# A change to a kernel

A Trainium2 kernel in raw Bass. Each change is traced through the code before it is run; then its result is given, and at the end why.

## The inputs

From the reference program:

~~~python
kernel_name = 'mk_prb_d1_jaxref_r8_01c802'
~~~

The reference program's inputs, by name, type and shape:

~~~text
L0_attn_x: float32 [32, 256, 128]
L0_attn_wq: float32 [128, 1024]
L0_attn_wk: float32 [128, 256]
L0_attn_wv: float32 [128, 256]
L0_attn_wr: float32 [128, 64]
L0_attn_wo: float32 [1024, 128]
L0_ffn_Win: float32 [128, 64]
L0_ffn_bin_: float32 [64]
L0_ffn_W1: float32 [64, 16]
L0_ffn_b1: float32 [64, 16]
L0_ffn_W2: float32 [64, 16]
L0_ffn_b2: float32 [64]
L0_ffn_Wout: float32 [64, 128]
L0_ffn_bout: float32 [128]
~~~

## The kernel

This version passes the check below. Parts that the changes do not touch are left out, as marked.

~~~python
import concourse.bass as bass
from concourse import mybir
from contextlib import ExitStack
import numpy as np
B, N, E = 32, 256, 128
NH, NKV, D, ND = 16, 4, 64, 4
# ... lines 7 to 12 stand in the diff
EPS = 1.0e-5
ROUND = 12582912.0
TURN = 6.283185
C_ID, C_TRI, C_BEFORE, C_FREQ, C_COLS = 0, 128, 256, 384, 385
# ... lines 17 to 25 left out
def routed_attention_block(nc, x, wq, wk, wv, wr, wo, Win, bin_, W1, b1, W2, b2, Wout, bout, consts, out):
# ... lines 27 to 29 left out
    with ctx:
        def sb(name, shape, dt=fp32):
            return ctx.enter_context(nc.sbuf_tensor(name, shape, dt))
        def sem(name):
            return ctx.enter_context(nc.semaphore(name))
        cst = sb("cst", [128, C_COLS])
        ident = cst[:, C_ID:C_ID + 128]
        ident_bf = sb("ident_bf", [128, 128], bf16)
# ... lines 38 to 41 left out
        quarter = sb("quarter", [128, 1])
# ... lines 43 to 49 left out
        wo_sb = sb("wo_sb", [128, HP, E])
        win_sb = sb("win_sb", [128, M])
        wout_sb = sb("wout_sb", [128, NB, E])
        bin_sb = sb("bin_sb", [128, 1])
        b2_sb = sb("b2_sb", [128, 1])
        w1_sb = sb("w1_sb", [128, INNER])
        b1_sb = sb("b1_sb", [128, INNER])
# ... lines 57 to 77 left out
        smax = sb("smax", [128, NB * NH, 1])
        ssum = sb("ssum", [128, NB * NH, 1])
        wslot = sb("wslot", [128, 2, NB, NH, 2])
        pos_bf = sb("pos_bf", [128, NB * NH, 2], bf16)
# ... lines 82 to 88 stand in the diff
        neg_s = sb("neg_s", [128, 2, 3, 512])
        neg_max = sb("neg_max", [128, 2, 4])
        expd = sb("expd", [128, 2, 3, 512])
        total = sb("total", [128, 2, 4])
        recip = sb("recip", [128, 2, 4])
        coef = sb("coef", [128, 2, 4])
        sums = sb("sums", [128, 2, 768])
# ... lines 96 to 102 stand in the diff
        part = sb("part", [128, NB, E])
        res = sb("res", [128, 2, NB, E])
        wk_in = prod[:, 0, 0, 0:NKV * D]
        st = expd[:, 0, 0, 0:B * NB * 6].rearrange("p (t c) -> p t c", c=6)
        def pb(name):
            return ctx.enter_context(nc.psum_tensor(name, [128, 512], fp32))
        p_score = [pb(f"p_score{u}") for u in range(3)]
        p_q, p_k, p_misc, p_pt, p_y = (pb(n) for n in ("p_q", "p_k", "p_misc", "p_pt", "p_y"))
        consts_in, weights_in = sem("consts_in"), sem("weights_in")
        x_all_in, norm_step, std_ready = sem("x_all_in"), sem("norm_step"), sem("std_ready")
        norm_sync, weights_made, consts_made = sem("norm_sync"), sem("weights_made"), sem("consts_made")
        zeroed, stats_read = sem("zeroed"), sem("stats_read")
        x_ln_in = [sem("x_ln_in0"), sem("x_ln_in1")]
        x_res_in = [sem("x_res_in0"), sem("x_res_in1")]
        stored = [sem("stored0"), sem("stored1")]
        xn_made, xnT_mm, xnT_made = sem("xn_made"), sem("xnT_mm"), sem("xnT_made")
        logits_mm, logits_made, sT_made = sem("logits_mm"), sem("logits_made"), sem("sT_made")
        route_step, mem_made, slot_made, slot_exp = sem("route_step"), sem("mem_made"), sem("slot_made"), sem("slot_exp")
        diff_made, wslot_made = sem("diff_made"), sem("wslot_made")
        pos_mm, pos_sel, pos_made = sem("pos_mm"), sem("pos_sel"), sem("pos_made")
        code_mm, code_made = sem("code_mm"), sem("code_made")
        v_mm, v_made = sem("v_mm"), sem("v_made")
        turn_mm, turn_made, whole_made = sem("turn_mm"), sem("turn_made"), sem("whole_made")
        frac_made, abs_made, table_made = sem("frac_made"), sem("abs_made"), sem("table_made")
# ... lines 127 to 132 stand in the diff
        relu_made, g_step = sem("relu_made"), sem("g_step")
        pe_waited, dve_waited = sem("pe_waited"), sem("dve_waited")
        out_mm, out_read, out_made = sem("out_mm"), sem("out_read"), sem("out_made")
        WEIGHT_LOADS = 7 + 6 * NB
        x_tok = x.rearrange("b (n p) e -> p b n e", p=128)
        out_tok = out.rearrange("b (n p) e -> p b n e", p=128)
# ... lines 139 to 145 stand in the diff
            return b * 8 + (16 - 8 * par)
        def body(eng, steps, prologue):
            prologue()
            steps(0, 0, True)
            with eng.Fori(0, (B - 2) // 2) as i:
# ... lines 151 to 160 left out
        def _(sp):
            def load_ln(nb, par):
                wait(sp, xn_made, nb - 1)
                sp.dma_start(x_ln[:, par], x_tok[:, bass.ds(nb, 1)]).then_inc(x_ln_in[par], 16)
            def place(b, hp, par):
                H, r = b * HP + hp, hp % 2
                wait(sp, rot_made, 2 * H + 2)
                wait(sp, score_mm, 6 * H - 6)
                if hp == 0:
                    sp.wait_ge(code_made, 2 * b + 2)
                for h in range(2):
                    sp.dma_start(qk[64 * h:64 * h + 64, r, :, h, :], rot[64 * h:64 * h + 64, r]).then_inc(qk_in[r], 16)
# ... lines 173 to 181 stand in the diff
                sp.dma_start(wk_in, wk).then_inc(weights_in, 16)
                sp.dma_start(wv_sb[:, :], wv).then_inc(weights_in, 16)
                sp.dma_start(wr_sb[:, :], wr).then_inc(weights_in, 16)
                sp.dma_start(wo_sb[:, :, :], wo.rearrange("(h p) e -> p h e", p=128)).then_inc(weights_in, 16)
                sp.dma_start(win_sb[:, :], Win).then_inc(weights_in, 16)
                sp.dma_start(bout_sb[:, :], bout.rearrange("(o e) -> o e", o=1).broadcast_to([128, E])).then_inc(weights_in, 16)
                col = lambda v: v.rearrange("(m o) -> m o", o=1)
                for blk in range(NB):
                    rows = slice(64 * blk, 64 * blk + 64)
                    for dst, src in ((w1_sb, W1), (b1_sb, b1), (w2_sb, W2)):
                        sp.dma_start(dst[rows, :], src).then_inc(weights_in, 16)
                    sp.dma_start(bin_sb[rows, :], col(bin_)).then_inc(weights_in, 16)
                    sp.dma_start(b2_sb[rows, :], col(b2)).then_inc(weights_in, 16)
                load_ln(0, 0)
                sp.dma_start(x_res[:, 0], x_tok[:, 0:1]).then_inc(x_res_in[0], 16)
# ... lines 197 to 208 stand in the diff
                        if more:
# ... lines 210 to 219 stand in the diff
            sp.wait_ge(stored[0], 16 * (B // 2))
            sp.wait_ge(stored[1], 16 * (B // 2))
        @block.tensor
        def _(pe):
# ... lines 224 to 230 stand in the diff
            def logits(nb, par):
                pe.wait_ge(xnT_made, nb + 1)
                for blk in range(NB):
                    mm(p_misc[:, 64 * blk:64 * blk + 64], xnT[:, par, 128 * blk:128 * blk + 128], wr_sb[:, :],
                       start=True, stop=True)
                for blk in range(NB):
                    last = mm(p_misc[64 * blk:64 * blk + 64, 128:256], win_sb[:, :],
                              xnT[:, par, 128 * blk:128 * blk + 128], start=True, stop=True)
                last.then_inc(logits_mm, 1)
# ... lines 240 to 246 stand in the diff
                last.then_inc(v_mm, 1)
            def positions(nb, par):
                pe.wait_ge(mem_made, nb + 1)
                pe.wait_ge(v_made, nb + 1)
                m = mem_bf[:, :, :].rearrange("p (n h) d -> p n (h d)", n=NB)
                mm(p_misc[:, 0:64], before_bf[:, :], m[:, 0], start=True, stop=True)
                mm(p_misc[:, 64:128], ones_bf[:, :], m[:, 0], start=True, stop=False)
                mm(p_misc[:, 64:128], before_bf[:, :], m[:, 1], start=False, stop=True).then_inc(pos_mm, 1)
            def codes(nb, par):
                pe.wait_ge(slot_made, nb + 1)
                pe.wait_ge(pos_sel, nb + 1)
                pe.sem_inc(pe_waited, 1)
                for s in range(2):
                    for blk in range(NB):
# ... lines 261 to 277 stand in the diff
                pe.wait_ge(xnT_made, b + 1)
                wait(pe, q_prod, H)
                mm(p_q[:, 0:256], wq_sb[:, 128 * hp:128 * hp + 128], xnT[:, par], start=True, stop=True)
                mm(p_q[:, 256:512], wq_rot[:, 128 * hp:128 * hp + 128], xnT[:, par], start=True, stop=True).then_inc(q_mm, 1)
                if hp % 2 == 0:
                    wait(pe, k_prod, H)
# ... lines 284 to 287 left out
            def scores(b, g):
# ... lines 289 to 293 left out
                wait(pe, score_neg, 3 * G - 2)
                for s in range(2):
                    last = mm(p_score[0][:, 256 * s:256 * s + 256], q[:, 256 * s:256 * s + 128], key[:, :, 0:128],
                              start=True, stop=True)
                last.then_inc(score_mm, 1)
                for s in range(2):
                    wait(pe, score_neg, 3 * G - 1 + s)
                    mm(p_score[1 + s][:, :], q[:, 256 * s + 128:256 * s + 256], key, start=True, stop=True).then_inc(score_mm, 1)
            def transpose_probs(b, g):
                G = b * NH + g
                pe.wait_ge(probs_made, G + 1)
                wait(pe, pt_made, G)
                for j in range(3):
                    last = nc.tensor.transpose(p_pt[:, 128 * j:128 * j + 128], probs[:, g % 2, 128 * j:128 * j + 128], ident)
                last.then_inc(pt_mm, 1)
            def mix_values(b, g, par):
                G, h, kv = b * NH + g, g % 2, g // (NH // NKV)
                pe.wait_ge(pt_made, G + 1)
                pe.wait_ge(v_made, b + 1)
                if h == 0:
                    wait(pe, yT_made, b * HP + g // 2)
# ... lines 315 to 331 stand in the diff
                pe.wait_ge(weights_in, 16 * WEIGHT_LOADS)
                pe.wait_ge(weights_made, 5)
                transpose_x(0, 0)
                logits(0, 0)
# ... lines 336 to 349 stand in the diff
                    if there:
                        transpose_probs(lb, g)
                    lb, g, there = lagged(b, k, 4)
                    if there:
                        mix_values(lb, g, par if k >= 4 else 1 - par)
                    if k < NH and k % 2 == 1:
                        hp = (k + 3) // 2
                        if hp < HP:
                            project(b, hp, par)
                        elif more:
                            project(b + 1, hp - HP, 1 - par)
                    if more and k == 0:
# ... lines 362 to 378 stand in the diff
            def keep_xT(nb, par):
                act.wait_ge(xnT_mm, nb + 1)
                wait(act, q_mm, HP * (nb - 1))
                fn(xnT[:, par], p_misc[:, 0:256], ACT.Copy).then_inc(xnT_made, 1)
            def keep_logits(nb):
                act.wait_ge(logits_mm, nb + 1)
                wait(act, wslot_made, nb)
                wait(act, relu_made, INNER * nb)
                fn(lg[:, :, :].rearrange("p a d -> p (a d)"), p_misc[:, 0:128], ACT.Copy).then_inc(logits_made, 1)
                fn(sT[:, :], p_misc[:, 128:256], ACT.Identity, bias=bin_sb[:, 0:1]).then_inc(sT_made, 1)
            def keep_values(nb, par):
                act.wait_ge(v_mm, nb + 1)
                wait(act, y_mm, NH * (nb - 1))
                fn(v_sb[:, par].rearrange("p n d -> p (n d)"), p_misc[:, :], ACT.Copy).then_inc(v_made, 1)
            def slot_exps(nb):
                act.wait_ge(diff_made, nb + 1)
                wait(act, wslot_made, nb)
                fn(se[:, :, :], sv[:, :, :], ACT.Exp).then_inc(slot_exp, 1)
            def keep_codes(nb, par):
                act.wait_ge(code_mm, nb + 1)
                for r in range(2):
# ... lines 400 to 415 stand in the diff
                    wait(act, g_step, INNER * nb + j - 3)
                    fn(hT[:, j % 4], sT[:, :], ACT.Relu, bias=b1_sb[:, j:j + 1], scale=w1_sb[:, j:j + 1]).then_inc(relu_made, 1)
            def exps(b, g):
                G, r = b * NH + g, g % 2
                act.wait_ge(score_neg, 3 * G + 1)
                wait(act, slots_added, 2 * G - 3)
                wait(act, probs_made, G - 1)
                for s in range(2):
                    last = fn(expd[:, r, 0, 256 * s:256 * s + 256], neg_s[:, r, 0, 256 * s:256 * s + 256], ACT.Exp,
                              bias=neg_max[:, r, s:s + 1], scale=-1.0, accum_out=total[:, r, s:s + 1])
                last.then_inc(exp_made, 1)
                wait(act, slots_added, 2 * G - 2)
                for s in range(2):
                    act.wait_ge(score_neg, 3 * G + 2 + s)
                    fn(expd[:, r, 1 + s, :], neg_s[:, r, 1 + s, :], ACT.Exp, bias=neg_max[:, r, 2 + s:3 + s], scale=-1.0,
                       accum_out=total[:, r, 2 + s:3 + s]).then_inc(exp_made, 1)
            def keep_probsT(b, g):
                G = b * NH + g
# ... lines 434 to 444 stand in the diff
                keep_xT(0, 0)
                keep_logits(0)
# ... lines 447 to 460 stand in the diff
                    lb, g, there = lagged(b, k, 3)
                    if there:
# ... lines 463 to 487 stand in the diff
            tt, ts, stt = nc.vector.tensor_tensor, nc.vector.tensor_scalar, nc.vector.scalar_tensor_tensor
            lgv = lg[:, :, :]
            def norm(nb, par):
                dve.wait_ge(x_ln_in[par], loads_of(nb, par))
                wait(dve, xnT_mm, nb)
                for blk in range(NB):
                    t = nb * NB + blk
                    last = ts(xn[:, blk, :], x_ln[:, par, blk, :], mean[:, bass.ds(t, 1)], rstd[:, bass.ds(t, 1)],
                              ALU.subtract, ALU.mult)
# ... lines 497 to 503 stand in the diff
                    dve.wait_ge(route_step, nb * STEPS + count[0])
                if part == 0:
                    dve.wait_ge(logits_made, nb + 1)
                    wait(dve, pos_mm, nb)
                    wait(dve, code_mm, nb)
                    l = lambda a, b_: lgv[:, :, a:b_]
                    tt(ge0[:, :, :], l(0, 1).broadcast_to([128, NB * NH, 3]), l(1, 4), ALU.is_ge)
# ... lines 511 to 513 left out
                    tt(win[:, :, 1:2], ge1[:, :, 0:1], ge1[:, :, 1:2], ALU.add)
                    step(tt(win[:, :, 2:4], ge0[:, :, 1:3], ge1[:, :, :], ALU.add))
                    tt(win[:, :, 0:1], win[:, :, 0:1], ge0[:, :, 2:3], ALU.add)
                    tt(win[:, :, 1:2], win[:, :, 1:2], ge0[:, :, 0:1], ALU.subtract)
                    tt(win[:, :, 2:3], win[:, :, 2:3], ge2[:, :, :], ALU.subtract)
                    step(tt(win[:, :, 3:4], win[:, :, 3:4], ge2[:, :, :], ALU.add))
                    for n, (op, bound) in enumerate(((ALU.is_ge, 2.0), (ALU.is_ge, 1.0), (ALU.is_le, 0.0), (ALU.is_le, 1.0))):
# ... lines 521 to 526 stand in the diff
                    step(tt(slot[:, 0, :, 2:3], mem[:, :, 2:3], low[:, :, :], ALU.is_gt))
                    step(tt(slot[:, 1], mem[:, :, :], slot[:, 0], ALU.subtract))
                    ins = tt(sel[:, :, 0, :], slot[:, 0], lgv, ALU.mult)
                    ins.then_inc(slot_made, 1)
                    step(tt(sel[:, :, 1, :], slot[:, 1], lgv, ALU.mult))
                    step(nc.vector.tensor_reduce(sv[:, :, :], sel[:, :, :, :], AX.X, ALU.add))
                    step(tt(smax[:, :, :], sv[:, :, 0:1], sv[:, :, 1:2], ALU.max))
                    assert count[0] == 10
                    tt(sv[:, :, :], sv[:, :, :], smax[:, :, :].broadcast_to([128, NB * NH, 2]), ALU.subtract).then_inc(diff_made, 1)
                else:
# ... lines 537 to 540 left out
                    tt(w, se[:, :, :], ssum[:, :, :].broadcast_to([128, NB * NH, 2]), ALU.mult).then_inc(wslot_made, 1)
                    dve.wait_ge(pos_mm, nb + 1)
                    pos = p_misc[:, 0:128].rearrange("p (a d) -> p a d", d=ND)
                    tt(sel[:, :, 0, :], pos, slot[:, 0], ALU.mult)
                    tt(sel[:, :, 1, :], pos, slot[:, 1], ALU.mult).then_inc(pos_sel, 1)
# ... lines 546 to 562 stand in the diff
                    wait(dve, rot_made, 2 * H - 1 + what)
                    for c in range(2):
                        last = tt(prod[:, what, c].rearrange("p (s i) -> p s i", s=2),
                                  bank[:, 256 * c:256 * c + 256].rearrange("p (o i) -> p o i", o=1).broadcast_to([128, 2, N]),
                                  table[:, c], ALU.mult)
                    last.then_inc(prod_done, 1)
            def negate(b, g):
# ... lines 570 to 572 left out
                wait(dve, exp_made, 3 * G - 5)
                dve.sem_inc(dve_waited, 1)
                for s in range(2):
                    cols = slice(256 * s, 256 * s + 256)
                    last = ttr(out=neg_s[:, r, 0, cols], in0=p_score[0][:, cols], in1=causal0[:, :, :].rearrange("p t j -> p (t j)"),
                               scale=-SCALE, scalar=3.0e38, op0=ALU.add, op1=ALU.min, accum_out=neg_max[:, r, s:s + 1])
                last.then_inc(score_neg, 1)
                for s in range(2):
                    dve.wait_ge(score_mm, 3 * G + 2 + s)
                    wait(dve, exp_made, 3 * G - 4 + s)
                    dve.sem_inc(dve_waited, 1)
                    ttr(out=neg_s[:, r, 1 + s, :], in0=p_score[1 + s][:, :], in1=causal1[:, :, :].rearrange("p t j -> p (t j)"),
                        scale=-SCALE, scalar=3.0e38, op0=ALU.add, op1=ALU.min,
                        accum_out=neg_max[:, r, 2 + s:3 + s]).then_inc(score_neg, 1)
            def combine(b, g, par):
# ... lines 588 to 591 left out
                tt(coef[:, r].rearrange("p (n s) -> p n s", n=NB), wslot[:, par, :, g, :],
                   recip[:, r].rearrange("p (n s) -> p n s", n=NB), ALU.mult).then_inc(coef_step, 1)
                dve.wait_ge(coef_step, 4 * G + 2)
                dve.wait_ge(slots_added, 2 * G + 2)
                wait(dve, pt_mm, G - 1)
                p0, p1 = probs[:, r, 0:128], probs[:, r, 128:384]
                ts(p0, sums[:, r, 0:128], coef[:, r, 0:1], None, ALU.mult).then_inc(coef_step, 1)
                ts(p1, sums[:, r, 256:512], coef[:, r, 2:3], None, ALU.mult).then_inc(coef_step, 1)
                dve.wait_ge(coef_step, 4 * G + 3)
                stt(p0, sums[:, r, 128:256], coef[:, r, 1:2], p0, ALU.mult, ALU.add)
                dve.wait_ge(coef_step, 4 * G + 4)
                stt(p1, sums[:, r, 512:768], coef[:, r, 3:4], p1, ALU.mult, ALU.add).then_inc(probs_made, 1)
            def gate(nb, par, js):
# ... lines 605 to 617 stand in the diff
                for blk in range(NB):
                    last = tt(res[:, par, blk, :], part[:, blk, :], bout_sb[:, :], ALU.add)
                last.then_inc(out_made, 1)
            def prologue():
                dve.wait_ge(consts_in, 16)
                for dst, src in ((ident_bf, ident), (before_bf, cst[:, C_BEFORE:C_BEFORE + 128])):
                    nc.vector.tensor_copy(dst[:, :], src).then_inc(consts_made, 1)
                nc.vector.memset(ones_bf[:, :], 1.0).then_inc(consts_made, 1)
                nc.vector.memset(quarter[:, :], float(np.pi / 2))
                nc.vector.memset(eps[:, :], EPS)
                nc.vector.memset(causal1[:, :, 0:128], 0.0)
                nc.vector.memset(slot[:, :, :, :], 0.0)
                tri = cst[:, C_TRI:C_TRI + 128]
                for t in range(2):
# ... lines 632 to 638 stand in the diff
                        nc.vector.bn_stats(st[:, bass.ds(tile, 1), :].rearrange("p a b -> p (a b)"),
                                           stage[:, bass.ds(tile * 128, 128)]).then_inc(stats_read, 1)
                dve.wait_ge(stats_read, B * NB)
# ... lines 642 to 653 left out
                ts(vb[:, :], va[:, :], 1.0 / E, None, ALU.mult).then_inc(norm_sync, 1)
# ... lines 655 to 658 left out
                step(tt(vb[:, :], rstd[:, :], rstd[:, :], ALU.mult))
                step(tt(vb[:, :], vb[:, :], va[:, :], ALU.mult))
                step(ts(vb[:, :], vb[:, :], -0.5, 1.5, ALU.mult, ALU.add))
                step(tt(rstd[:, :], rstd[:, :], vb[:, :], ALU.mult))
# ... lines 663 to 674 stand in the diff
                for k in range(NH + (0 if more else 2)):
                    if k < NH:
                        negate(b, k)
# ... lines 678 to 715 stand in the diff
                for what, prod_done in enumerate((q_prod, k_prod)):
                    pool.wait_ge(prod_done, H + 1)
                    tt(rot[:, r, what], prod[:, what, 0], prod[:, what, 1], ALU.add).then_inc(rot_made, 1)
            def add_slots(b, g):
                G, r = b * NH + g, g % 2
                pool.wait_ge(exp_made, 3 * G + 1)
                wait(pool, probs_made, G - 1)
                e = expd[:, r, 0].rearrange("p (s t j) -> p s t j", s=2, t=2)
                tt(sums[:, r, 0:256].rearrange("p (s j) -> p s j", s=2), e[:, :, 0], e[:, :, 1], ALU.add).then_inc(slots_added, 1)
                pool.wait_ge(exp_made, 3 * G + 3)
                tt(sums[:, r, 256:768].rearrange("p (s j) -> p s j", s=2), expd[:, r, 1:3, 0:256], expd[:, r, 1:3, 256:512],
                   ALU.add).then_inc(slots_added, 1)
            def prologue():
                nc.gpsimd.memset(wout_sb[:, :, :], 0.0).then_inc(zeroed, 1)
                nc.gpsimd.memset(qk[:, :, :, :, :], 0.0).then_inc(zeroed, 1)
                pool.wait_ge(weights_in, 16 * WEIGHT_LOADS)
                halves = lambda t: t.rearrange("p (h c f) -> p h c f", c=2, f=F)
                q_from, q_to = halves(wq_sb[:, :]), halves(wq_rot[:, :])
                nc.gpsimd.tensor_scalar(q_to[:, :, 0], q_from[:, :, 1], -1.0, None, ALU.mult).then_inc(weights_made, 1)
                nc.gpsimd.tensor_copy(q_to[:, :, 1], q_from[:, :, 0]).then_inc(weights_made, 1)
                k_from = halves(wk_in)
                both = lambda v: v.rearrange("p h (o f) -> p h o f", o=1).broadcast_to([128, NKV, 2, v.shape[-1]])
# ... lines 738 to 745 stand in the diff
                    lb, g, there = lagged(b, k, 1)
                    if there:
                        add_slots(lb, g)
                    if k < NH and k % 2 == 0:
                        hp = (k + 2) // 2
                        if hp < HP:
# ... lines 752 to 760 stand in the diff
def kernel(**inputs):
    import numpy as _np
    import concourse.bacc as _bacc
# ... lines 764 to 777 left out
~~~

## The check

Each version is built for the chip and then run in the instruction-level simulator with its race detector on. The run must end, and the outputs must be finite and agree with the reference within bounds. A version can fail by a data race, a semaphore race, a deadlock, NaN or inf, wrong values, a read of memory that it has not written, or a refusal by the build. The simulator fills memory that was never written with NaN and refuses most reads of bytes that still belong to an earlier tile.

## Change 1, to the kernel above

~~~diff
--- before.py
+++ after.py
@@ -7,6 +7,8 @@
 HP = NH // 2
 NB = N // 128
 F = D // 2
+GH = 128 // F
+NG = NH // GH
 M, INNER = 64, 16
 SCALE = float(D) ** -0.5
 BIG = 1.0e9
@@ -82,7 +84,8 @@
         code = sb("code", [64, 2, 2, 2 * N])
         turns = sb("turns", [128, 2, 2 * N])
         whole = sb("whole", [128, 2, 2 * N])
-        cs = sb("cs", [128, 2, HP, 2, 2 * N])
+        cs = sb("cs", [128, 2, NG, 2, 2 * N])
+        pair_cs = sb("pair_cs", [128, 2, 2, 2 * N])
         prod = sb("prod", [128, 2, 2, 2 * N])
         rot = sb("rot", [128, 2, 2, 2 * N])
         qk = sb("qk", [128, 2, 2, 2, 2 * N])
@@ -96,7 +99,7 @@
         probs = sb("probs", [128, 2, 384])
         probsT = sb("probsT", [128, 2, 384])
         v_sb = sb("v_sb", [128, 2, NB, NKV * D])
-        yT = sb("yT", [128, HP, N])
+        yT = sb("yT", [128, 2, HP, N])
         sT = sb("sT", [128, 128])
         hT = sb("hT", [128, 4, 128])
         gT = sb("gT", [128, 2, 128])
@@ -127,6 +130,7 @@
         q_mm, k_mm, q_prod, k_prod = sem("q_mm"), sem("k_mm"), sem("q_prod"), sem("k_prod")
         rot_made = sem("rot_made")
         qk_in = [sem("qk_in0"), sem("qk_in1")]
+        pair_cs_in = [sem("pair_cs_in0"), sem("pair_cs_in1")]
         score_mm, score_neg, exp_made, slots_added = sem("score_mm"), sem("score_neg"), sem("exp_made"), sem("slots_added")
         coef_step, probs_made, pt_mm, pt_made = sem("coef_step"), sem("probs_made"), sem("pt_mm"), sem("pt_made")
         y_mm, yT_made = sem("y_mm"), sem("yT_made")
@@ -139,7 +143,6 @@
         def wait(eng, s, value):
             if not (isinstance(value, int) and value <= 0):
                 eng.wait_ge(s, value)
-        TURNS = {7: (0,), 8: (1, 2), 9: (3, 4), 10: (5, 6), 11: (7,)}
         def first(b):
             return isinstance(b, int) and b == 0
         def loads_of(b, par):
@@ -173,9 +176,19 @@
                     head = 2 * hp + h
                     c0 = 64 - 64 * h
                     sp.dma_start(qk[c0:c0 + ND, r, :, h, :], code[ND * head:ND * head + ND, par]).then_inc(qk_in[r], 16)
+            def replicate(b, hp, par):
+                H, r = b * HP + hp, hp % 2
+                sp.wait_ge(table_made, 4 * b + (2 if hp < GH // 2 else 4))
+                wait(sp, q_prod, H - 1)
+                wait(sp, k_prod, H - 1)
+                for h in range(2):
+                    rows = cs[64 * (hp % 2) + F * h:64 * (hp % 2) + F * h + F, par, hp // 2]
+                    for half in range(2):
+                        to = 64 * h + F * half
+                        sp.dma_start(pair_cs[to:to + F, r], rows).then_inc(pair_cs_in[r], 16)
             def prologue():
                 sp.dma_start(cst[:, :], consts).then_inc(consts_in, 16)
-                stage = cs[:, 1].rearrange("p a b c -> p (a b c)").rearrange("p (t n e) -> p t n e", t=B, n=NB)
+                stage = cs[:, :, :, :, :].rearrange("p q a b c -> p (q a b c)").rearrange("p (t n e) -> p t n e", t=B, n=NB)
                 for q in range(4):
                     sp.dma_start(stage[:, 8 * q:8 * q + 8], x_tok[:, 8 * q:8 * q + 8]).then_inc(x_all_in, 16)
                 sp.dma_start(wq_sb[:, :], wq).then_inc(weights_in, 16)
@@ -197,12 +210,24 @@
                 sp.wait_ge(zeroed, 2)
                 for blk in range(NB):
                     sp.dma_start(wout_sb[64 * blk:64 * blk + 64, blk, :], Wout).then_inc(weights_in, 16)
+                replicate(0, 0, 0)
+                replicate(0, 1, 0)
                 place(0, 0, 0)
             def steps(b, par, more):
                 for k in range(NH):
                     if k == 0 and more:
                         load_ln(b + 1, 1 - par)
-                    if k == 7:
+                    if k % 2 == 0 and k < NH - 2:
+                        place(b, k // 2 + 1, par)
+                    if k == NH - 2 and more:
+                        place(b + 1, 0, 1 - par)
+                    if k % 2 == 0:
+                        hp = k // 2 + 2
+                        if hp < HP:
+                            replicate(b, hp, par)
+                        elif more:
+                            replicate(b + 1, hp - HP, 1 - par)
+                    if k == NH - 1:
                         if not first(b):
                             sp.wait_ge(out_made, b)
                             sp.dma_start(out_tok[:, bass.ds(b - 1, 1)], res[:, 1 - par]).then_inc(stored[1 - par], 16)
@@ -210,10 +235,6 @@
                             if not first(b):
                                 sp.wait_ge(stored[1 - par], loads_of(b - 1, 1 - par))
                             sp.dma_start(x_res[:, 1 - par], x_tok[:, bass.ds(b + 1, 1)]).then_inc(x_res_in[1 - par], 16)
-                    if k % 2 == 0 and k < NH - 2:
-                        place(b, k // 2 + 1, par)
-                    if k == NH - 2 and more:
-                        place(b + 1, 0, 1 - par)
             body(sp, steps, prologue)
             sp.wait_ge(out_made, B)
             sp.dma_start(out_tok[:, B - 1:B], res[:, (B - 1) % 2]).then_inc(stored[(B - 1) % 2], 16)
@@ -224,7 +245,7 @@
             mm = nc.tensor.matmul
             def transpose_x(nb, par):
                 pe.wait_ge(xn_made, nb + 1)
-                wait(pe, turn_made, HP * nb)
+                wait(pe, out_read, nb - 2)
                 for blk in range(NB):
                     last = nc.tensor.transpose(p_misc[:, 128 * blk:128 * blk + 128], xn[:, blk, :], ident)
                 last.then_inc(xnT_mm, 1)
@@ -240,7 +261,6 @@
             def values(nb, par):
                 pe.wait_ge(logits_made, nb + 1)
                 pe.wait_ge(sT_made, nb + 1)
-                wait(pe, out_read, nb - 1)
                 for blk in range(NB):
                     last = mm(p_misc[:, 256 * blk:256 * blk + 256], xnT[:, par, 128 * blk:128 * blk + 128],
                               wv_sb[:, :], start=True, stop=True)
@@ -261,17 +281,17 @@
                         at = 256 * s + 128 * blk
                         last = nc.tensor.transpose(p_misc[0:64, at:at + 128], slot[:, s, NH * blk:NH * blk + NH, :].rearrange("p h d -> p (h d)"), ident)
                 last.then_inc(code_mm, 1)
-            def turn(nb, hp):
-                if hp == 0:
+            def turn(nb, t):
+                if t == 0:
                     pe.wait_ge(pos_made, nb + 1)
                     pe.wait_ge(code_made, 2 * nb + 2)
-                wait(pe, turn_made, HP * nb + hp)
+                wait(pe, turn_made, NG * nb + t)
                 for s in range(2):
                     for blk in range(NB):
                         at = 256 * s + 128 * blk
-                        for h in range(2):
-                            one = pos_bf[:, NH * blk + 2 * hp + h, s:s + 1].broadcast_to([128, D])
-                            last = mm(p_misc[64 * h:64 * h + 64, at:at + 128], one, ident_bf[:, :], start=True, stop=True)
+                        for h in range(GH):
+                            one = pos_bf[:, NH * blk + GH * t + h, s:s + 1].broadcast_to([128, F])
+                            last = mm(p_misc[F * h:F * h + F, at:at + 128], one, ident_bf[:, :], start=True, stop=True)
                 last.then_inc(turn_mm, 1)
             def project(b, hp, par):
                 H = b * HP + hp
@@ -315,17 +335,13 @@
                 rows, vs = slice(64 * h, 64 * h + 64), slice(D * kv, D * kv + D)
                 mm(p_y[rows, 0:256], v_sb[:, par, 0, vs], probsT[:, g % 2, 0:256], start=True, stop=False)
                 mm(p_y[rows, 128:256], v_sb[:, par, 1, vs], probsT[:, g % 2, 256:384], start=False, stop=True).then_inc(y_mm, 1)
-            def project_out(b, par, *bank_read):
-                for s, value in bank_read:
-                    pe.wait_ge(s, value)
+            def project_out(b, par, blk):
                 pe.wait_ge(yT_made, HP * b + HP)
                 pe.wait_ge(g_step, INNER * (b + 1))
-                for blk in range(NB):
-                    o = p_misc[:, 128 * blk:128 * blk + 128]
-                    for hp in range(HP):
-                        mm(o, yT[:, hp, 128 * blk:128 * blk + 128], wo_sb[:, hp, :], start=(hp == 0), stop=False)
-                    last = mm(o, gT[:, par, :], wout_sb[:, blk, :], start=False, stop=True)
-                last.then_inc(out_mm, 1)
+                o = p_misc[:, 128 * blk:128 * blk + 128]
+                for hp in range(HP):
+                    mm(o, yT[:, par, hp, 128 * blk:128 * blk + 128], wo_sb[:, hp, :], start=(hp == 0), stop=False)
+                mm(o, gT[:, par, :], wout_sb[:, blk, :], start=False, stop=True).then_inc(out_mm, 1)
             def prologue():
                 pe.wait_ge(consts_in, 16)
                 pe.wait_ge(consts_made, 3)
@@ -336,14 +352,12 @@
                 values(0, 0)
                 positions(0, 0)
                 codes(0, 0)
-                for hp in range(HP):
-                    turn(0, hp)
+                for t in range(NG):
+                    turn(0, t)
                 project(0, 0, 0)
                 project(0, 1, 0)
             def steps(b, par, more):
                 for k in range(NH + (0 if more else 4)):
-                    if more and 7 <= k < 11:
-                        turn(b + 1, 2 * (k - 7))
                     if k < NH:
                         scores(b, k)
                     lb, g, there = lagged(b, k, 3)
@@ -362,17 +376,26 @@
                         transpose_x(b + 1, 1 - par)
                     if more and k == 1:
                         logits(b + 1, 1 - par)
-                    if k == 4 and not first(b):
-                        project_out(b - 1, 1 - par, *(((logits_made, b + 2), (sT_made, b + 2)) if more else ((turn_made, HP * B),)))
+                    if more and k == 2:
+                        values(b + 1, 1 - par)
+                    if more and k == 3:
+                        positions(b + 1, 1 - par)
                     if more and k == 5:
-                        values(b + 1, 1 - par)
-                        positions(b + 1, 1 - par)
-                    if more and k == 6:
                         codes(b + 1, 1 - par)
-                    if more and 7 <= k < 11:
-                        turn(b + 1, 2 * (k - 7) + 1)
+                    if more and 6 <= k < 6 + NG:
+                        turn(b + 1, k - 6)
+                    if k == 11 and not first(b):
+                        if more:
+                            pe.wait_ge(turn_made, NG * (b + 2))
+                        else:
+                            pe.wait_ge(out_read, b - 1)
+                        project_out(b - 1, 1 - par, 0)
+                    if k == 12 and not first(b):
+                        project_out(b - 1, 1 - par, 1)
             body(pe, steps, prologue)
-            project_out(B - 1, (B - 1) % 2, (out_read, B - 1))
+            pe.wait_ge(out_read, B - 1)
+            for blk in range(NB):
+                project_out(B - 1, (B - 1) % 2, blk)
         @block.scalar
         def _(act):
             fn = nc.scalar.activation
@@ -400,16 +423,17 @@
                     wait(act, qk_in[r], 64 * (HP // 2) * (nb - 1))
                 fn(code[:, par, 0, :], p_misc[0:64, :], ACT.Copy, scale=-1.0, bias=1.0).then_inc(code_made, 1)
                 fn(code[:, par, 1, :], p_misc[0:64, :], ACT.Copy, scale=-BIG).then_inc(code_made, 1)
-            def keep_turns(nb, hp):
-                act.wait_ge(turn_mm, HP * nb + hp + 1)
-                wait(act, frac_made, HP * nb + hp - 1)
-                fn(turns[:, hp % 2], p_misc[:, :], ACT.Copy, scale=cst[:, C_FREQ:C_FREQ + 1]).then_inc(turn_made, 1)
+            def keep_turns(nb, t):
+                act.wait_ge(turn_mm, NG * nb + t + 1)
+                wait(act, frac_made, NG * nb + t - 1)
+                fn(turns[:, t % 2], p_misc[:, :], ACT.Copy, scale=cst[:, C_FREQ:C_FREQ + 1]).then_inc(turn_made, 1)
             def trig(nb, par):
-                act.wait_ge(abs_made, HP * (nb + 1))
-                act.wait_ge(frac_made, HP * (nb + 1))
-                cos, sin = cs[:, par, :, 0, :], cs[:, par, :, 1, :]
-                fn(cos, cos, ACT.Sin, bias=quarter[:, 0:1], scale=-TURN).then_inc(table_made, 1)
-                fn(sin, sin, ACT.Sin, scale=TURN).then_inc(table_made, 1)
+                for groups in (slice(0, 1), slice(1, NG)):
+                    if groups.start == 0:
+                        act.wait_ge(abs_made, NG * (nb + 1))
+                    cos, sin = cs[:, par, groups, 0, :], cs[:, par, groups, 1, :]
+                    fn(cos, cos, ACT.Sin, bias=quarter[:, 0:1], scale=-TURN).then_inc(table_made, 1)
+                    fn(sin, sin, ACT.Sin, scale=TURN).then_inc(table_made, 1)
             def relus(nb, js):
                 for j in js:
                     act.wait_ge(sT_made, nb + 1)
@@ -434,11 +458,11 @@
                 act.wait_ge(pt_mm, G + 1)
                 wait(act, y_mm, G - 1)
                 fn(probsT[:, g % 2], p_pt[:, 0:384], ACT.Copy).then_inc(pt_made, 1)
-            def keep_yT(b, hp):
+            def keep_yT(b, hp, par):
                 act.wait_ge(y_mm, 2 * (b * HP + hp) + 2)
                 if hp == 0:
-                    wait(act, out_mm, b)
-                fn(yT[:, hp], p_y[:, 0:256], ACT.Copy).then_inc(yT_made, 1)
+                    wait(act, out_mm, NB * (b - 1))
+                fn(yT[:, par, hp], p_y[:, 0:256], ACT.Copy).then_inc(yT_made, 1)
             def prologue():
                 act.wait_ge(norm_sync, 1)
                 fn(vc[:, :], vb[:, :], ACT.Sqrt, bias=eps[:, 0:1]).then_inc(std_ready, 1)
@@ -447,14 +471,16 @@
                 keep_values(0, 0)
                 slot_exps(0)
                 keep_codes(0, 0)
-                for hp in range(HP):
-                    keep_turns(0, hp)
+                for t in range(NG):
+                    keep_turns(0, t)
                 trig(0, 0)
                 relus(0, range(INNER))
             def steps(b, par, more):
                 for k in range(NH + (0 if more else 4)):
-                    if more and 7 <= k < 11:
-                        keep_turns(b + 1, 2 * (k - 7))
+                    if more and k == 4:
+                        slot_exps(b + 1)
+                    if more and k == 12:
+                        trig(b + 1, 1 - par)
                     lb, g, there = lagged(b, k, 1)
                     if there:
                         exps(lb, g)
@@ -463,25 +489,21 @@
                         keep_probsT(lb, g)
                     lb, g, there = lagged(b, k, 4)
                     if there and g % 2 == 1:
-                        keep_yT(lb, g // 2)
+                        keep_yT(lb, g // 2, par if k >= 4 else 1 - par)
                     if not more:
                         continue
                     if k == 0:
                         keep_xT(b + 1, 1 - par)
                     if k == 1:
                         keep_logits(b + 1)
+                    if k == 2:
+                        keep_values(b + 1, 1 - par)
                     if k == 5:
-                        keep_values(b + 1, 1 - par)
-                        slot_exps(b + 1)
-                    if k == 6:
                         keep_codes(b + 1, 1 - par)
-                    if 7 <= k < 11:
-                        keep_turns(b + 1, 2 * (k - 7) + 1)
-                    if k == 12:
-                        trig(b + 1, 1 - par)
-                    if k in (2, 3, 4, 8):
-                        j = (2, 3, 4, 8).index(k)
-                        relus(b + 1, range(4 * j, 4 * j + 4))
+                    if 6 <= k < 6 + NG:
+                        keep_turns(b + 1, k - 6)
+                    if 2 <= k < 2 + INNER // 2:
+                        relus(b + 1, range(2 * (k - 2), 2 * (k - 2) + 2))
             body(act, steps, prologue)
         @block.vector
         def _(dve):
@@ -497,7 +519,7 @@
                 last.then_inc(xn_made, 1)
             def route(nb, par, part):
                 STEPS = 12
-                count = [0 if part == 0 else 10]
+                count = [(0, 4, 10)[part]]
                 def step(ins):
                     count[0] += 1
                     ins.then_inc(route_step, 1)
@@ -521,6 +543,7 @@
                         last = ts(mem[:, :, n:n + 1], win[:, :, n:n + 1], bound, None, op)
                     step(last)
                     nc.vector.tensor_copy(mem_bf[:, :, :], mem[:, :, :]).then_inc(mem_made, 1)
+                elif part == 1:
                     nc.vector.tensor_copy(slot[:, 0, :, 0:1], mem[:, :, 0:1])
                     tt(slot[:, 0, :, 1:2], mem[:, :, 1:2], mem[:, :, 0:1], ALU.is_gt)
                     step(tt(low[:, :, :], mem[:, :, 0:1], mem[:, :, 1:2], ALU.add))
@@ -546,17 +569,17 @@
                     dve.wait_ge(pos_sel, nb + 1)
                     with nc.allow_low_precision(reason="positions are integers below 256, exact in bf16"):
                         nc.vector.tensor_reduce(pos_bf[:, :, :], sel[:, :, :, :], AX.X, ALU.add).then_inc(pos_made, 1)
-            def rounds(nb, hp):
-                dve.wait_ge(turn_made, HP * nb + hp + 1)
-                wait(dve, frac_made, HP * nb + hp - 1)
-                ts(whole[:, hp % 2], turns[:, hp % 2], ROUND, -ROUND, ALU.add, ALU.add).then_inc(whole_made, 1)
-            def absolutes(nb, par, hp):
-                dve.wait_ge(frac_made, HP * nb + hp + 1)
-                stt(cs[:, par, hp, 0, :], cs[:, par, hp, 1, :], -1.0, cs[:, par, hp, 1, :], ALU.mult, ALU.max).then_inc(abs_made, 1)
-            def rotate(b, hp, par):
+            def rounds(nb, t):
+                dve.wait_ge(turn_made, NG * nb + t + 1)
+                wait(dve, frac_made, NG * nb + t - 1)
+                ts(whole[:, t % 2], turns[:, t % 2], ROUND, -ROUND, ALU.add, ALU.add).then_inc(whole_made, 1)
+            def absolutes(nb, par, t):
+                dve.wait_ge(frac_made, NG * nb + t + 1)
+                stt(cs[:, par, t, 0, :], cs[:, par, t, 1, :], -1.0, cs[:, par, t, 1, :], ALU.mult, ALU.max).then_inc(abs_made, 1)
+            def rotate(b, hp):
                 H = b * HP + hp
-                dve.wait_ge(table_made, 2 * b + 2)
-                table = cs[:, par, hp].rearrange("p c (s i) -> p c s i", s=2)
+                dve.wait_ge(pair_cs_in[hp % 2], 64 * (b * (HP // 2) + hp // 2 + 1))
+                table = pair_cs[:, hp % 2].rearrange("p c (s i) -> p c s i", s=2)
                 for what, (bank, mm_done, n, prod_done) in enumerate(((p_q, q_mm, H + 1, q_prod),
                                                                       (p_k, k_mm, b * (HP // 2) + hp // 2 + 1, k_prod))):
                     dve.wait_ge(mm_done, n)
@@ -605,13 +628,13 @@
                 for j in js:
                     dve.wait_ge(relu_made, INNER * nb + j + 1)
                     if j == 0:
-                        wait(dve, out_mm, nb - 1)
+                        wait(dve, out_mm, NB * (nb - 1))
                         ts(gT[:, par], hT[:, 0], w2_sb[:, 0:1], b2_sb[:, 0:1], ALU.mult, ALU.add).then_inc(g_step, 1)
                     else:
                         dve.wait_ge(g_step, INNER * nb + j)
                         stt(gT[:, par], hT[:, j % 4], w2_sb[:, j:j + 1], gT[:, par], ALU.mult, ALU.add).then_inc(g_step, 1)
             def finish(b, par):
-                dve.wait_ge(out_mm, b + 1)
+                dve.wait_ge(out_mm, NB * (b + 1))
                 dve.wait_ge(x_res_in[par], loads_of(b, par))
                 tt(part[:, :, :], p_misc[:, 0:256].rearrange("p (n e) -> p n e", n=NB), x_res[:, par], ALU.add).then_inc(out_read, 1)
                 dve.wait_ge(out_read, b + 1)
@@ -632,7 +655,7 @@
                     nc.vector.tensor_copy(causal0[:, t], tri)
                     nc.vector.tensor_copy(causal1[:, t, 128:256], tri)
                 dve.wait_ge(x_all_in, 64)
-                stage = cs[:, 1].rearrange("p a b c -> p (a b c)")
+                stage = cs[:, :, :, :, :].rearrange("p q a b c -> p (q a b c)")
                 with dve.Fori(0, B * NB // 8) as i:
                     for t in range(8):
                         tile = i * 8 + t
@@ -663,12 +686,13 @@
                 norm(0, 0)
                 route(0, 0, 0)
                 route(0, 0, 1)
-                for hp in range(HP):
-                    rounds(0, hp)
-                    if hp >= 1:
-                        absolutes(0, 0, hp - 1)
-                absolutes(0, 0, HP - 1)
-                rotate(0, 0, 0)
+                route(0, 0, 2)
+                for t in range(NG):
+                    rounds(0, t)
+                    if t >= 1:
+                        absolutes(0, 0, t - 1)
+                absolutes(0, 0, NG - 1)
+                rotate(0, 0)
                 dve.wait_ge(weights_in, 16 * WEIGHT_LOADS)
                 gate(0, 0, range(INNER))
             def steps(b, par, more):
@@ -678,38 +702,35 @@
                     if k < NH and k % 2 == 0:
                         hp = (k + 2) // 2
                         if hp < HP:
-                            rotate(b, hp, par)
+                            rotate(b, hp)
                         elif more:
-                            rotate(b + 1, 0, 1 - par)
+                            rotate(b + 1, 0)
                     lb, g, there = lagged(b, k, 2)
                     if there:
                         combine(lb, g, par if k >= 2 else 1 - par)
-                    if k == 5 and not first(b):
+                    if k == 13 and not first(b):
                         finish(b - 1, 1 - par)
                     if not more:
                         continue
                     if k == 0:
                         norm(b + 1, 1 - par)
-                    if k == 1:
-                        route(b + 1, 1 - par, 0)
-                    if k == 6:
-                        route(b + 1, 1 - par, 1)
-                    for hp in TURNS.get(k - 1, ()):
-                        absolutes(b + 1, 1 - par, hp)
-                    for hp in TURNS.get(k, ()):
-                        rounds(b + 1, hp)
-                    if k in (3, 4, 5, 9):
-                        j = (3, 4, 5, 9).index(k)
-                        gate(b + 1, 1 - par, range(4 * j, 4 * j + 4))
+                    if 2 <= k < 5:
+                        route(b + 1, 1 - par, k - 2)
+                    if 8 <= k < 8 + NG:
+                        absolutes(b + 1, 1 - par, k - 8)
+                    if 7 <= k < 7 + NG:
+                        rounds(b + 1, k - 7)
+                    if 3 <= k < 3 + INNER // 2:
+                        gate(b + 1, 1 - par, range(2 * (k - 3), 2 * (k - 3) + 2))
             body(dve, steps, prologue)
             finish(B - 1, (B - 1) % 2)
         @block.gpsimd
         def _(pool):
             tt = nc.gpsimd.tensor_tensor
-            def part_turns(nb, par, hp):
-                pool.wait_ge(whole_made, HP * nb + hp + 1)
+            def part_turns(nb, par, t):
+                pool.wait_ge(whole_made, NG * nb + t + 1)
                 wait(pool, k_prod, HP * (nb - 1))
-                tt(cs[:, par, hp, 1, :], turns[:, hp % 2], whole[:, hp % 2], ALU.subtract).then_inc(frac_made, 1)
+                tt(cs[:, par, t, 1, :], turns[:, t % 2], whole[:, t % 2], ALU.subtract).then_inc(frac_made, 1)
             def add_rotated(b, hp):
                 H, r = b * HP + hp, hp % 2
                 wait(pool, qk_in[r], 64 * (b * (HP // 2) + hp // 2))
@@ -738,8 +759,8 @@
                 nc.gpsimd.tensor_copy(wk_two[:, :, :, :], both(wk_in.rearrange("p (h d) -> p h d", h=NKV))).then_inc(weights_made, 1)
                 nc.gpsimd.tensor_scalar(wk_rot[:, :, :, 0:F], both(k_from[:, :, 1]), -1.0, None, ALU.mult).then_inc(weights_made, 1)
                 nc.gpsimd.tensor_copy(wk_rot[:, :, :, F:D], both(k_from[:, :, 0])).then_inc(weights_made, 1)
-                for hp in range(HP):
-                    part_turns(0, 0, hp)
+                for t in range(NG):
+                    part_turns(0, 0, t)
                 add_rotated(0, 0)
             def steps(b, par, more):
                 for k in range(NH + (0 if more else 1)):
@@ -752,9 +773,8 @@
                             add_rotated(b, hp)
                         elif more:
                             add_rotated(b + 1, 0)
-                    if more:
-                        for hp in TURNS.get(k, ()):
-                            part_turns(b + 1, 1 - par, hp)
+                    if more and 7 <= k < 7 + NG:
+                        part_turns(b + 1, 1 - par, k - 7)
             body(pool, steps, prologue)
 _INS = ["L0_attn_x", "L0_attn_wq", "L0_attn_wk", "L0_attn_wv", "L0_attn_wr", "L0_attn_wo", "L0_ffn_Win", "L0_ffn_bin_",
         "L0_ffn_W1", "L0_ffn_b1", "L0_ffn_W2", "L0_ffn_b2", "L0_ffn_Wout", "L0_ffn_bout"]
~~~

### Trace

1. Hunks in order.
- Constants: GH = 128//32 = 4, NG = 4.
- SBUF: `cs` becomes [128,2,NG,2,512]; `pair_cs` is new; `yT` gains a parity dimension. Semaphores `pair_cs_in[0/1]` are new, and TURNS is removed.
- SP: `replicate` copies `cs` to `pair_cs`; `stage` now spans all of `cs`; the x_res load and the store move to k=15.
- PE: `transpose_x` waits on out_read; `values` loses a wait; `turn` handles four heads; `project_out` is split per blk and moved from k=4 to k=11 and 12.
- ACT: keep_turns, trig (two halves, four increments), keep_yT and the relu schedule.
- DVE: route in three parts, rounds/absolutes per t, rotate reading `pair_cs`, gate waits and schedule, finish at k=13.
- Pool: part_turns per t at k=7..10.

2. Space and staging. `cs` was 2·8·2·512·4 = 64 KiB per partition and is now 32 KiB. `pair_cs` adds 8 KiB and `yT` adds 8 KiB, so use falls by 16 KiB. `stage` needs 32·2·128·4 = 32 KiB, exactly all of `cs`. The first write over it is Pool's part_turns(0,0,0), behind whole_made, which DVE raises after `dve.wait_ge(stats_read, B * NB)`. That closes the reuse.

3. Is `turn` legal with `p_misc[F * h:F * h + F, ...]`? The outputs start at 0, 32, 64 and 96 with 32 columns each. The Trainium skill's TensorE page names these column tile starts. Each write is a complete single-matmul group, so no accumulation is lost. Legal.

4. Who fills `pair_cs` before rotate? For H = 8b+hp, four DMAs of 16 give 64 on `pair_cs_in[hp%2]`, and rotate waits for 64·(4b+hp//2+1). For hp=0, b=0 that is 64; for hp=7, b=31 it is 64·128 = 8192. Source rows 64·(hp%2)+32h of group hp//2 match `GH * t + h`. Reuse waits q_prod and k_prod ≥ H-1, meaning rotate of H-2 is finished, so the DMAs of H and of H-2 never share a semaphore in flight. The full increment is awaited, as the skill's DMA page asks.

5. Could `trig` without its frac_made wait read early? `absolutes` waits `frac_made, NG * nb + t + 1` on DVE before raising abs_made. ACT waits for abs_made 4(nb+1), so Pool's sine writes precede it through DVE. For b=0 the wait is 4, then table_made reaches 2 and 4; for nb=31 it ends at 128. The replicate thresholds 4b+2 and 4b+4 agree. Closed.

6. `p_misc`, the removed waits. transpose_x(1) skips `out_read` (-1), though keep_turns(0,3) read the bank. PE also waits xn_made ≥ 2; DVE raises it in norm(1), after rounds(0,3) waited turn_made 4. For nb=2 the same chain passes through rounds(1,3). For later nb, out_read nb-2 covers finish(nb-3). Values wait for both logits reads, positions for v_made, codes for pos_sel, and turn for code_made. project_out(b-1,0) waits turn_made 4(b+2). The bank is ordered.

7. `yT` reuse. keep_yT(b,0) waits out_mm 2(b-1), which project_out of b-2 supplies and which has the same parity. For b=2 this is 2, raised in iteration 1 at k=12; keep_yT(2,0) runs in iteration 2. The count fits.

8. `gT` reuse: does the same delay suit gate? The wait is
`wait(dve, out_mm, NB * (nb - 1))` at j=0,
and the caller is `if 3 <= k < 3 + INNER // 2: gate(b + 1, ...)`. So in iteration b at k=3, nb = b+1 and the value is 2b. The sources of out_mm are project_out(b-1,·,0) at `k == 11` and project_out(b-1,·,1) at `k == 12` of the same iteration b, each raising by 1.
- b=0: the value is 0, an int, so no wait is emitted.
- b=1, first Fori trip: out_mm must reach 2, but no project_out ran in iteration 0 because of `not first(b)`. The count is 0 when DVE reaches k=3.
- b=15 would need 30, with 28 present at k=3; the same pattern holds until the last iteration, where `more` is false.

9. Can PE reach k=12 while DVE sits at k=3 of b=1? DVE has issued negate(1,3), so score_neg reaches 3·20 = 60. PE at k=4 runs scores(1,4), G=20, needing 58, 59 and 60: satisfied. At k=5, G=21 needs `score_neg, 3 * G - 2` = 61. Only negate(1,4) at DVE k=4 raises it, behind the gate wait in DVE's queue. PE, whose matmuls keep program order, cannot get past to k=11. The cycle is DVE gate → out_mm 2 → PE k=12 → score_neg 61 → DVE k=4. The previous placement at k=4 needed only score_neg up to 60, which explains why the old one could proceed.

10. Could another path break the cycle? out_mm has no other increment, and no other engine raises score_neg. The first trip therefore cannot escape.

11. Remaining places. SP at k=12 waits for trig at ACT k=12, which needs DVE k=11; rotate(b+1,0) at DVE k=14 follows it, so no cycle exists there. The store at k=15 waits out_made b from finish at k=13; this is consistent. Route counts start at 0, 4 and 10, and `assert count[0] == 10` holds after six steps from 4.

12. Weighing: the new copies, tables and bank sharing come out ordered. The gate wait for 2b against a project_out moved to k=11 and 12 forms a cycle on every schedule in the first loop trip, before any output beyond the early ones. The forecast is that the run hangs.

Verdict before the run: it deadlocks (chance of passing: 3 in 100).

### Result

The version deadlocked.

~~~text
DeadlockException: Deadlock detected!
simulate(): machine quiescent with 17 timeline(s) still parked — deadlock:
  Core 0: DVE waits for PE, PE waits for DVE.
  The program has branches, so an instruction said to be still to come may never run.
  Core 0: DVE is stuck at I-6051 (TensorScalarPtr, kernel.py:632): out_mm (Sem164) is 0 and must be >= 2. PE I-1736 (Matmult, kernel.py:344) would add 1, but comes 193 instructions after I-1427, where PE is stuck; 7 more instructions would add to it.
  Core 0: PE is stuck at I-1427 (Matmult, kernel.py:316): score_neg (Sem151) is 60 and must be >= 61. DVE I-10025 (ISA, kernel.py:600) adds 1 on each pass of its loop, and DVE is stuck in that loop at I-6051; 143 more instructions would add to it.
  Core 0: ACT is stuck at I-3443 (Activation, kernel.py:441): g_step (Sem161) is 32 
~~~

## Trying a fix

Steps 8 and 9 found this fault: DVE's wait for `out_mm` >= 2 is the one at `j == 0` in `gate`, and PE's wait for `score_neg` 61 stands ahead of `project_out`. The two slots of `gT` must hold three blocks, so the running sum needs its own tile.

~~~diff
--- before.py
+++ after.py
@@ -104,4 +104,5 @@
         hT = sb("hT", [128, 4, 128])
         gT = sb("gT", [128, 2, 128])
+        gsum = sb("gsum", [128, 128])
         part = sb("part", [128, NB, E])
         res = sb("res", [128, 2, NB, E])
@@ -629,9 +630,12 @@
                     dve.wait_ge(relu_made, INNER * nb + j + 1)
                     if j == 0:
-                        wait(dve, out_mm, NB * (nb - 1))
-                        ts(gT[:, par], hT[:, 0], w2_sb[:, 0:1], b2_sb[:, 0:1], ALU.mult, ALU.add).then_inc(g_step, 1)
+                        wait(dve, g_step, INNER * nb)
+                        ts(gsum[:, :], hT[:, 0], w2_sb[:, 0:1], b2_sb[:, 0:1], ALU.mult, ALU.add).then_inc(g_step, 1)
                     else:
                         dve.wait_ge(g_step, INNER * nb + j)
-                        stt(gT[:, par], hT[:, j % 4], w2_sb[:, j:j + 1], gT[:, par], ALU.mult, ALU.add).then_inc(g_step, 1)
+                        if j == INNER - 1:
+                            wait(dve, out_mm, NB * (nb - 1))
+                        into = gT[:, par] if j == INNER - 1 else gsum[:, :]
+                        stt(into, hT[:, j % 4], w2_sb[:, j:j + 1], gsum[:, :], ALU.mult, ALU.add).then_inc(g_step, 1)
             def finish(b, par):
                 dve.wait_ge(out_mm, NB * (b + 1))
@@ -722,5 +726,7 @@
                         rounds(b + 1, k - 7)
                     if 3 <= k < 3 + INNER // 2:
-                        gate(b + 1, 1 - par, range(2 * (k - 3), 2 * (k - 3) + 2))
+                        gate(b + 1, 1 - par, range(2 * (k - 3), min(2 * (k - 3) + 2, INNER - 1)))
+                    if k == 13:
+                        gate(b + 1, 1 - par, (INNER - 1,))
             body(dve, steps, prologue)
             finish(B - 1, (B - 1) % 2)
~~~

Terms 0 to 14 now build in `gsum` without waiting for PE. Term 15 writes `gT` at k=13, behind `finish(b - 1)`, which already waits for the same `out_mm` count 2b. The next `relus` needs that term's `g_step` only at j=3 of the following iteration. `gsum` costs 512 bytes per partition, against 16 KiB freed. The main risk is a second fault in the new copies or bank sharing that the hang hid. Chance of passing: 82 in 100.

The patched version passed the check.

The pass confirms that the cycle is gone and that the `gT` hunks together keep the outputs right; the patched version was not run on a chip. It cures the fault: term 15 still waits for `project_out` to finish with its slot. Terms 0 to 14 no longer wait for `out_mm`, but "without waiting for PE" goes too far: through `relu_made` and `sT_made` they still depend on PE's `logits`. It costs `gsum`, and `hT[:, 3]` is held until k=13. The `g_step` wait at j=0 was not tested alone. Copying a full sum from `gsum` to `gT` at k=13 was not tried.

## Why change 1 failed

A semaphore wait can be met only if its producer's queue, up to the increments that the wait needs, depends on nothing that stands behind the waiter, directly or through other queues. That follows from the code's counts and queue order. Before the change `project_out` ran at k=4, ahead of the first `scores` call that needed DVE past its gate. The Trainium skill's page on debugging hangs names an unsatisfiable set of semaphore waits as a cause, so a chip would hang too (not run).

The trace in hindsight. The forecast was right; steps 8 and 9 decided it.

One phrase in step 12 is false: "before any output beyond the early ones". No output is stored at all. The store of b=0 waits for `out_made` 1 from `finish` at k=13 of iteration 1, and DVE stops at k=3. The "two halves" of `trig` in step 1 are not halves: `slice(0, 1)` takes one group of `cs` and `slice(1, NG)` takes three.

The first run settles the cycle. The bank, copy and `yT` orders of steps 4 to 7 lie partly beyond its stop, but the patched version keeps those lines and passed.

To carry over. When a producer moves later in its queue, or a consumer earlier, recompute for every consumer of its semaphore the needed count against the count present at its place. Then check whether the producer's queue, ahead of the increments still missing, needs anything that stands behind that consumer, directly or through other queues, as `out_mm` and `score_neg` do here.
